# A change to a kernel

A Trainium2 kernel in raw Bass. Each change is traced through the code before it is run; then its result is given, and at the end why.

## The inputs

From the reference program:

~~~python
kernel_name = 'mk_gps_d1_gnn_r32_1caf4e'
~~~

The reference program's inputs, by name, type and shape:

~~~text
x: float32 [3125, 256]
src: int32 [50000]
dst: int32 [50000]
edge_attr_128: float32 [50000, 128]
L0_gnn_W_edge: float32 [128, 256]
L0_gnn_b_edge: float32 [256]
L0_gnn_W1: float32 [256, 256]
L0_gnn_b1: float32 [256]
L0_gnn_W2: float32 [256, 256]
L0_gnn_b2: float32 [256]
L0_gnn_eps: float32 []
L0_gnn_gamma: float32 [256]
L0_gnn_beta: float32 [256]
L0_mix_Wq: float32 [256, 256]
L0_mix_Wkv: float32 [512, 256]
L0_mix_Wproj: float32 [256, 256]
L0_mix_bproj: float32 [256]
L0_ffn_Wr: float32 [256, 8]
L0_ffn_br: float32 [8]
L0_ffn_ln_g: float32 [8, 256]
L0_ffn_ln_b: float32 [8, 256]
L0_ffn_W1: float32 [8, 256, 1024]
L0_ffn_b1: float32 [8, 1024]
L0_ffn_W2: float32 [8, 1024, 256]
L0_ffn_b2: float32 [8, 256]
~~~

## The kernel

This version passes the check below. Parts that the changes do not touch are left out, as marked.

~~~python
import concourse.bass as bass
from concourse import mybir
from contextlib import ExitStack
F32 = mybir.dt.float32
F32R = mybir.dt.float32r
I32 = mybir.dt.int32
ALU = mybir.AluOpType
ACT = mybir.ActivationFunctionType
AX = mybir.AxisListType
PE = mybir.EngineType.PE
# ... lines 11 to 16 stand in the diff
EXPERTS, HIDDEN = 8, 1024
HEAD_DIM = 32
HALVES = DIM // P
TILE = 125
TILES = NODES // TILE
CHUNK_TILES = 5
CHUNKS = TILES // CHUNK_TILES
GT = 6
GROUP = GT * P
GROUPS = -(-EDGES // GROUP)
TAIL = EDGES - (GROUPS - 1) * GROUP
# ... lines 28 to 32 left out
WINDOWS = -(-NODES // WINDOW)
COLS = 448
# ... lines 35 to 52 stand in the diff
STAGES = 4
LEAD = ((0,), (1, 2), (3, 4))
# ... lines 55 to 61 stand in the diff
    def __call__(self, ins):
# ... lines 63 to 65 left out
def build(nc, a, out):
    with ExitStack() as ctx:
        def sb(name, shape, dt=F32):
            return ctx.enter_context(nc.sbuf_tensor(name, shape, dt))
        def sem(name):
            return ctx.enter_context(nc.semaphore(name))
        node_table = nc.dram_tensor("node_table", [NODES, DIM], F32).ap()
        token_table = nc.dram_tensor("token_table", [NODES, DIM], F32).ap()
        split_table = nc.dram_tensor("split_table", [EXPERTS, P, 2 * W_COLS], F32).ap()
        def next_offset():
            return -(-nc.sbuf_base // 32) * 32
        hT_offset = next_offset()
# ... lines 78 to 80 left out
        work_offset = next_offset()
        work = sb("work", [P, 9216])
        wts_offset = next_offset()
        wts = sb("wts", [P, 10752])
        def view(t, lo, *dims):
            n = 1
            for d in dims:
                n *= d
            v = t[:, lo:lo + n]
            if len(dims) == 2:
                v = v.rearrange("p (a b) -> p a b", b=dims[1])
            if len(dims) == 3:
                v = v.rearrange("p (a b c) -> p a b c", b=dims[1], c=dims[2])
            return v
# ... lines 95 to 100 left out
        z1 = view(work, 0, 2, HALVES, COLS)
        y_cur = [view(work, o, HALVES, CHUNK_TILES * TILE) for o in (0, 1250, 5120, 6370, 7620)]
        ob = view(work, 6400, 2, 2 * CHUNK_TILES, P)
# ... lines 104 to 124 stand in the diff
        z_lo = nc.alloc_sbuf_tensor_at("z_lo", [P, 2, HALVES, COLS], F32R, offset=work_offset + 4 * 7168)
        early = wts[:, 5376:]
        dst_i = early[0:GROUPS, 0:GROUP].bitcast(I32)
# ... lines 128 to 163 left out
        ln_g = sb("ln_g", [P, EXPERTS, HALVES])
        ln_b = sb("ln_b", [P, EXPERTS, HALVES])
        iota_i = sb("iota_i", [P, P], I32)
        iota_f = sb("iota_f", [P, P])
        part_i = sb("part_i", [P, 1], I32)
        part_f = sb("part_f", [P, 1])
        ident = sb("ident", [P, P])
# ... lines 171 to 175 left out
        ek = sb("ek", [P, DIM])
# ... lines 177 to 184 stand in the diff
        attn_w = sb("attn_w", [P, HALVES, DIM])
        bn = sb("bn", [P, HALVES, COL_CHUNKS, 6])
# ... lines 187 to 191 left out
        ex = sb("ex", [P, 6, EXPERTS])
        exi = sb("exi", [P, EXPERTS], I32)
        tokid = sb("tokid", [P, TILES])
        tokid_i = sb("tokid_i", [P, TILES], I32)
# ... lines 196 to 207 stand in the diff
        eaT_out = pair01[:, :, 0:3 * P]
        numbers = bank[7][:, 3 * P:4 * P]
        x_in = [sem(f"x_in{c}") for c in range(CHUNKS)]
        consts_in = sem("consts_in")
# ... lines 212 to 226 left out
        pool_passed = sem("pool_passed")
# ... lines 228 to 245 left out
        eaT_ps = sem("eaT_ps")
# ... lines 247 to 268 left out
        ao_ps = sem("ao_ps")
# ... lines 270 to 311 left out
        lists_ready = sem("lists_ready")
        raw_in = [sem(f"raw_in{u}") for u in range(RAWS)]
# ... lines 314 to 344 stand in the diff
            return v.rearrange("q h (p k) -> q h k p", k=CHUNK_TILES)
# ... lines 346 to 357 left out
        def transpose_edges(pe, n, r, u, fresh=False, tiles=GT):
# ... lines 359 to 364 left out
        def embed_edges(pe, n, u, fresh=False):
# ... lines 366 to 386 left out
        def aggregate(pe, n, u, fresh=False):
# ... lines 388 to 397 left out
        def copy_edges(act, n, u, fresh, alone=0):
# ... lines 399 to 445 left out
        def add_window(dve, n, start, mixed, fresh=False):
# ... lines 447 to 471 left out
        def store_split(sp, i):
            e, lo = i // W_PIECES, i % W_PIECES * W_PIECE
            sp.wait_ge(raw_low, i + 1)
            sp.dma_start(split_table[e, :, lo:lo + W_PIECE], raw_hi[i % RAWS][:].bitcast(F32)).then_inc(split_stored[i % RAWS], 16)
            sp.dma_start(split_table[e, :, W_COLS + lo:W_COLS + lo + W_PIECE], raw_lo[i % RAWS][:].bitcast(F32)).then_inc(split_stored[i % RAWS], 16)
        def round_high(act, i):
            act.wait_ge(raw_in[i % RAWS], 16 * (i // RAWS + 1))
            if i >= RAWS:
                act.wait_ge(split_stored[i % RAWS], 32 * (i // RAWS))
            nc.scalar.copy(raw_hi[i % RAWS][:], raw[i % RAWS]).then_inc(raw_high, 1)
        def round_low(dve, i):
            dve.wait_ge(raw_high, i + 1)
            if i >= RAWS:
# ... lines 485 to 495 stand in the diff
                for d, s in node_rows(a["x"], xs[:, c * CHUNK_TILES:(c + 1) * CHUNK_TILES], c):
# ... lines 497 to 499 left out
            for name, t in (("dst", dst_i), ("src", src_i)):
# ... lines 501 to 503 left out
                sp.dma_start(t[GROUPS - 1:GROUPS, 0:TAIL], v[full:EDGES].unsqueeze(0)).then_inc(ids_in, 16)
# ... lines 505 to 520 left out
            loads = [(br[:], a["L0_ffn_br"].partition_broadcast(P))]
            for n, name in enumerate(("L0_gnn_b1", "L0_gnn_b2", "L0_gnn_gamma", "L0_gnn_beta", "L0_mix_bproj")):
                loads.append((cvec[:, n], a[name].rearrange("(h p) -> p h", p=P)))
# ... lines 524 to 529 stand in the diff
                for d, s in node_rows(node_table, table_stage[:, c % STAGES], c):
                    sp.dma_start(d, s).then_inc(rows_stored[c % STAGES], 16)
            for i in range(RAWS):
                load_raw(sp, i)
            for n in range(2, GROUPS - 1):
                load_edges(sp, n, n, n % 2, False)
                with nc.allow_non_contiguous_dma(reason="small columns of constants"):
                    for s, d in loads[2 * (n - 2):2 * (n - 1)]:
                        sp.dma_start(s, d).then_inc(consts_in, 16)
# ... lines 539 to 553 left out
            with sp.If(again > 0):
                with sp.Fori(0, WINDOWS) as w:
                    n0 = (w + 1) * GROUPS
                    with sp.Fori(0, GROUPS - 1) as g:
                        load_edges(sp, g, n0 + g + 1, 0, False)
                    load_tail(sp, n0 + GROUPS, 0)
# ... lines 560 to 568 stand in the diff
                    sp.dma_start(d, s).then_inc(x1_stored[c], 16)
            def store_tokens(c):
                sp.wait_ge(tk_ready, c + 1)
                for d, s in node_rows(token_table, xs[:, c * CHUNK_TILES:(c + 1) * CHUNK_TILES], c):
                    sp.dma_start(d, s).then_inc(tk_stored, 16)
            for c in range(CHUNKS - 2):
# ... lines 575 to 607 stand in the diff
        def _(pool):
# ... lines 609 to 646 left out
            with pool.If(again > 0):
                with pool.Fori(0, WINDOWS) as w:
                    with pool.Fori(0, GROUPS) as g:
# ... lines 650 to 657 left out
                        for j in range(GT):
                            pool.indirect_dma_start(out=xg[j // 2][:, j % 2], out_offset=None, in_=node_table,
                                                    in_offset=bass.IndirectOffsetOnAxis(ap=idx_cur[:, j:j + 1], axis=0)
# ... lines 661 to 667 left out
            pool.wait_ge(tk_stored, 32 * CHUNKS)
# ... lines 669 to 712 stand in the diff
        def _(pe):
# ... lines 714 to 790 left out
            def mix_context(t):
# ... lines 792 to 794 left out
                for h in range(HALVES):
                    last = nc.tensor.matmul(bank[7][:, h * (P + 2):h * (P + 2) + P + 1], k_t[0:TILE, h * P:(h + 1) * P],
                                            v_t[0:TILE, h, 0:P + 1], start=(t == 0 and h == 0), stop=(t == TILES - 1),
                                            skip_group_check=True)
                last.then_inc(mx_ctx, 1)
            def context_transpose():
                pe.wait_ge(ctx_masked, 4)
                pe.wait_ge(mx_qT, TILES)
                for h in range(HALVES):
                    last = nc.tensor.transpose(bank[6][:, h * P:(h + 1) * P], ctx_m[:, h], ident[:])
                last.then_inc(attn_w_ps, 1)
# ... lines 806 to 836 left out
            for n in range(GROUPS):
# ... lines 838 to 843 left out
                if n == 0:
                    pe.wait_ge(top_ready, 1)
                    nc.tensor.transpose(bank[6][0:1, 0:GROUPS], gstat[:, 1:2], ident[0:GROUPS, 0:GROUPS]).then_inc(top_T, 1)
# ... lines 847 to 850 left out
                if n < 2 * TILES:
                    if n % 2 == 0:
                        mix_kv(n // 2)
                    else:
                        mix_q(n // 2)
# ... lines 856 to 861 stand in the diff
# ... lines 862 to 864 left out
            with pe.If(again > 0):
# ... lines 866 to 868 left out
                nc.tensor.transpose(bank[4][:, GT * GROUPS:(GT + 1) * GROUPS], rel[:, 0:P], ident[0:GROUPS, 0:GROUPS]).then_inc(pass_T, 1)
# ... lines 870 to 944 left out
            nc.tensor.matmul(bank[1][:, 0:2 * LIST], zeros[:, 0:P], zeros[:, 0:2 * LIST], start=True, stop=False,
                             skip_group_check=True)
# ... lines 947 to 954 left out
            for c in range(CHUNKS):
# ... lines 956 to 1039 stand in the diff
        def _(act):
            act.dma_start(b_edge[:], a["L0_gnn_b_edge"].partition_broadcast(P)).then_inc(small_in, 16)
# ... lines 1042 to 1047 left out
            def normalise_x(r, chunks):
                lo, hi = chunks[0] * CHUNK_TILES, (chunks[-1] + 1) * CHUNK_TILES
# ... lines 1050 to 1119 left out
            for n in range(GROUPS):
# ... lines 1121 to 1137 left out
# ... lines 1138 to 1143 stand in the diff
                    act.wait_ge(weights_in, WEIGHT_DMAS * 16)
                    nc.scalar.copy(w1_hi[:], w1[:]).then_inc(w12_high, 1)
                if n == 6:
                    nc.scalar.copy(w2_hi[:], w2[:]).then_inc(w12_high, 1)
# ... lines 1148 to 1215 left out
            for c in range(CHUNKS):
                weigh_slots(c, c % 2, c < 2)
# ... lines 1218 to 1269 stand in the diff
        def _(dve):
# ... lines 1271 to 1559 left out
            R, S = rt[0:TILE], rs[0:TILE]
            for s, src in ((0, lg), (1, R[:, 3])):
# ... lines 1562 to 1565 left out
                if s == 1:
                    nc.vector.tensor_tensor(S[:, 2], S[:, 1], S[:, 0], ALU.subtract).then_inc(gate_in, 1)
# ... lines 1568 to 1571 left out
            nc.vector.tensor_tensor(R[:, 2], R[:, 0], R[:, 1], ALU.add).then_inc(cnt_ready, 1)
# ... lines 1573 to 1575 left out
            for e in range(EXPERTS):
                last = nc.vector.tensor_tensor_scan(R[:, 5, :, e], ones[0:TILE, 0:TILES], total[:, :, e], 0.0,
# ... lines 1578 to 1590 stand in the diff
# ... lines 1591 to 1593 left out
            nc.vector.tensor_tensor(S[:, 5], S[:, 3], S[:, 4], ALU.mult).then_inc(gate_ready, 1)
# ... lines 1595 to 1602 left out
            def mark_slots(c, u, fresh):
# ... lines 1604 to 1617 left out
                for s in range(2):
                    wide = [TILE, CHUNK_TILES, P]
                    nc.vector.tensor_tensor(ob[0:TILE, u, s * CHUNK_TILES:(s + 1) * CHUNK_TILES],
# ... lines 1621 to 1634 stand in the diff
            nc.vector.tensor_copy(tok_i[:], slot_f[:, 2]).then_inc(tok_ready, 1)
# ... lines 1636 to 1701 stand in the diff
        'L0_gnn_b2', 'L0_gnn_eps', 'L0_gnn_gamma', 'L0_gnn_beta', 'L0_mix_Wq', 'L0_mix_Wkv', 'L0_mix_Wproj',
        'L0_mix_bproj', 'L0_ffn_Wr', 'L0_ffn_br', 'L0_ffn_ln_g', 'L0_ffn_ln_b', 'L0_ffn_W1', 'L0_ffn_b1', 'L0_ffn_W2',
# ... lines 1704 to 1719 left out
~~~

## The check

Each version is built for the chip and then run in the instruction-level simulator with its race detector on. The run must end, and the outputs must be finite and agree with the reference within bounds. A version can fail by a data race, a semaphore race, a deadlock, NaN or inf, wrong values, a read of memory that it has not written, or a refusal by the build. The simulator fills memory that was never written with NaN and refuses most reads of bytes that still belong to an earlier tile.

## Change 1, to the kernel above

~~~diff
--- before.py
+++ after.py
@@ -11,6 +11,7 @@
 DVE = mybir.EngineType.DVE
 ACT_ENGINE = mybir.EngineType.Activation
 POOL = mybir.EngineType.Pool
+SP = mybir.EngineType.SP
 P = 128
 NODES, DIM = 3125, 256
 EDGES, EDGE_DIM = 50000, 128
@@ -35,18 +36,23 @@
 COL_CHUNKS = -(-NODES // COLS)
 NODES_PAD = COLS * COL_CHUNKS
 H_COLS = NODES_PAD + WINDOW
-SLOTS = (2 * NODES + EXPERTS * (P - 1)) // P
-LIST = P // 2
-MAIN = SLOTS - 4
-TOKS = 4
-YS = 4
+SUBS = 2
+BLOCK = SUBS * P
+BLOCKS = (2 * NODES + EXPERTS * (BLOCK - 1)) // BLOCK
+MAIN = BLOCKS - 5
+LIST = SUBS * BLOCKS
+HID_CHUNKS = HIDDEN // P
+HID_PAIRS = HID_CHUNKS // 2
+TOKS = 2 * SUBS
+YS = 2 * SUBS
+WUPS = 3
 W_COLS = HALVES * HIDDEN + HIDDEN // P * DIM
 W_PIECE = 512
 RAWS = 3
 STORE_LAG = 6
 W_PIECES = W_COLS // W_PIECE
 SPLITS = EXPERTS * W_PIECES
-CONST_DMAS = 10
+CONST_DMAS = 11
 WEIGHT_DMAS = 7
 SPLIT = 3
 XROWS = 2 * CHUNKS * EXPERTS
@@ -55,7 +61,7 @@
 FAR = 8192
 LN_EPS = 1e-5
 DMA_ROWS = 112
-assert TAIL <= P and GROUPS % 2 == 0 and SLOTS <= LIST and YS == TOKS and MAIN % TOKS == 0 and MAIN % 2 == 0 and CHUNKS % 2 == 1 and 2 * (TILES + COL_CHUNKS) + 2 == GROUPS == SPLITS + 2
+assert TAIL <= P and GROUPS % 2 == 0 and LIST <= P and CHUNKS % 2 == 1 and 2 * (TILES + COL_CHUNKS) + 2 == GROUPS == SPLITS + 2
 class Chain:
     def __init__(self, eng, sem, base=0):
         self.eng, self.sem, self.base, self.n = eng, sem, base, 0
@@ -104,21 +110,26 @@
         oa = view(work, 0, 2, 2 * CHUNK_TILES, P)
         rt = view(work, 0, 6, TILES, EXPERTS)
         oh = work[:, 5120:5120 + 4 * CHUNK_TILES * LIST].rearrange("p (u s t c) -> p u s t c", u=2, s=2, t=CHUNK_TILES)
-        tok = view(work, 0, TOKS, DIM)
-        xeT = view(work, 1024, 2, HALVES, P)
-        hid = view(work, 1536, 2, HIDDEN)
-        ys = view(work, 3584, YS, DIM)
+        tok = view(work, 1280, TOKS, DIM)
+        xeT = view(work, 2304, 2, HALVES, BLOCK)
+        ys = view(work, 5376, YS, DIM)
         raw = [wts[:, u * W_PIECE:(u + 1) * W_PIECE] for u in range(RAWS)]
         raw_hi = [nc.alloc_sbuf_tensor_at(f"raw_hi{u}", [P, W_PIECE], F32R, offset=wts_offset + 4 * (RAWS + u) * W_PIECE)
                   for u in range(RAWS)]
         raw_lo = [nc.alloc_sbuf_tensor_at(f"raw_lo{u}", [P, W_PIECE], F32R, offset=wts_offset + 4 * (2 * RAWS + u) * W_PIECE)
                   for u in range(RAWS)]
-        bias = view(wts, 5376, 2, HIDDEN + DIM)
-        wsplit = nc.alloc_sbuf_tensor_at("wsplit", [P, 2, 2 * W_COLS], F32R, offset=hT_offset)
-        xeT_hi = nc.alloc_sbuf_tensor_at("xeT_hi", [P, 2, HALVES, P], F32R, offset=work_offset + 4 * 5120)
-        xeT_lo = nc.alloc_sbuf_tensor_at("xeT_lo", [P, 2, HALVES, P], F32R, offset=work_offset + 4 * 5632)
-        hidT_hi = nc.alloc_sbuf_tensor_at("hidT_hi", [P, HIDDEN // P, P], F32R, offset=work_offset + 4 * 6144)
-        hidT_lo = nc.alloc_sbuf_tensor_at("hidT_lo", [P, HIDDEN // P, P], F32R, offset=work_offset + 4 * 7168)
+        b1_rows = wts[0:EXPERTS * HID_CHUNKS, 4608:4608 + P]
+        bias = view(wts, 0, 2, DIM)
+        hid = view(wts, 512, 2, HID_CHUNKS, BLOCK)
+        w_half = HALVES * HIDDEN
+        assert work_offset == hT_offset + 4 * 19200 and w_half == HIDDEN // P * DIM
+        wdown = nc.alloc_sbuf_tensor_at("wdown", [P, 2, 16384], F32R, offset=hT_offset)
+        wup = [nc.alloc_sbuf_tensor_at(f"wup{i}", [P, 2, w_half], F32R, offset=hT_offset + 4 * (i + 1) * 2 * w_half)
+               for i in range(WUPS)]
+        xe_hi = nc.alloc_sbuf_tensor_at("xe_hi", [P, 2, HALVES, BLOCK], F32R, offset=work_offset + 4 * 3328)
+        xe_lo = nc.alloc_sbuf_tensor_at("xe_lo", [P, 2, HALVES, BLOCK], F32R, offset=work_offset + 4 * 4352)
+        hid_lo = nc.alloc_sbuf_tensor_at("hid_lo", [P, 2, HID_CHUNKS, BLOCK], F32R, offset=wts_offset + 4 * 512)
+        hid_hi = nc.alloc_sbuf_tensor_at("hid_hi", [P, 2, HID_CHUNKS, BLOCK], F32R, offset=wts_offset + 4 * 4608)
         h_hi = nc.alloc_sbuf_tensor_at("h_hi", [P, 2, HALVES, COLS], F32R, offset=work_offset + 4 * 1792)
         h_lo = nc.alloc_sbuf_tensor_at("h_lo", [P, 2, HALVES, COLS], F32R, offset=work_offset + 4 * 3584)
         z_hi = nc.alloc_sbuf_tensor_at("z_hi", [P, 2, HALVES, COLS], F32R, offset=work_offset + 4 * 5376)
@@ -177,8 +188,6 @@
         k_t = sb("k_t", [P, DIM])
         v_t = sb("v_t", [P, HALVES, P + 2])
         eq = sb("eq", [P, HALVES, TILE])
-        rq = sb("rq", [P, HALVES, TILE])
-        rk = sb("rk", [P, DIM])
         ctxT = sb("ctxT", [P, HALVES, P])
         ctx_m = sb("ctx_m", [P, HALVES, P])
         ksum_m = sb("ksum_m", [P, HALVES, P])
@@ -196,12 +205,12 @@
         slot_f = sb("slot_f", [P, 3, LIST])
         tok_i = sb("tok_i", [P, LIST], I32)
         row_i = sb("row_i", [P, LIST], I32)
-        ej = sb("ej", [P, 2, SLOTS])
-        ej_i = sb("ej_i", [1, SLOTS + 8], I32)
+        ej = sb("ej", [1, BLOCKS, EXPERTS])
+        ej_f = sb("ej_f", [1, BLOCKS])
+        ej_i = sb("ej_i", [1, BLOCKS], I32)
+        b1T = sb("b1T", [P, EXPERTS, HID_CHUNKS])
         first_i = sb("first_i", [1, EXPERTS], I32)
         more_i = sb("more_i", [1, 1], I32)
-        tokc = sb("tokc", [P, TOKS], I32)
-        rowc = sb("rowc", [P, 2], I32)
         banks = ctx.enter_context(nc.psum_tensor("banks", [P, 8 * 512], F32))
         bank = [banks[:, i * 512:(i + 1) * 512] for i in range(8)]
         pair01 = banks[:, 0:2 * 512].rearrange("p (b c) -> p b c", b=2)
@@ -314,31 +323,31 @@
         raw_high = sem("raw_high")
         raw_low = sem("raw_low")
         split_stored = [sem(f"split_stored{u}") for u in range(RAWS)]
-        w_in = [sem(f"w_in{u}") for u in range(2)]
+        b1_ps = sem("b1_ps")
+        b1_ready = sem("b1_ready")
+        ej_ready = sem("ej_ready")
+        wup_in = [sem(f"wup_in{i}") for i in range(WUPS)]
+        wdown_in = [sem(f"wdown_in{u}") for u in range(2)]
         bias_in = [sem(f"bias_in{u}") for u in range(2)]
-        xe_hi = sem("xe_hi")
         w_ready = sem("w_ready")
-        cur_ready = sem("cur_ready")
         tok_in = [sem(f"tok_in{i}") for i in range(TOKS)]
         tok_T = sem("tok_T")
-        xeT_half = sem("xeT_half")
-        xeT_low = sem("xeT_low")
-        hidT_low = sem("hidT_low")
-        hidT_high = sem("hidT_high")
+        xe_half = sem("xe_half")
+        xe_high = sem("xe_high")
+        xe_low = sem("xe_low")
         hid_ps = sem("hid_ps")
-        hid_b = sem("hid_b")
         hid_g = sem("hid_g")
-        hidT_ps = sem("hidT_ps")
+        hid_high = sem("hid_high")
+        hid_low = sem("hid_low")
         y_ps = sem("y_ps")
         y_b = sem("y_b")
         y_w = sem("y_w")
-        row_ready = sem("row_ready")
         acc_in = sem("acc_in")
         block = ctx.enter_context(nc.Block())
         def by_half(b):
             return b[:, 0:HALVES * P].rearrange("p (h c) -> p h c", h=HALVES)[:, :, 0:TILE]
         def experts_of(engine, j, n):
-            return nc.values_load_multi_w_load_instructions(ej_i[0:1, bass.ds(j + 3, n)], engines=(engine,), min_val=0,
+            return nc.values_load_multi_w_load_instructions(ej_i[0:1, j:j + n], engines=(engine,), min_val=0,
                                                             max_val=EXPERTS - 1)[1]
         def by_fives(nodes, c):
             v = nodes[:, :, c * CHUNK_TILES * TILE:(c + 1) * CHUNK_TILES * TILE]
@@ -485,11 +494,15 @@
                 dve.wait_ge(split_stored[i % RAWS], 32 * (i // RAWS))
             nc.vector.tensor_tensor(raw_lo[i % RAWS][:], raw[i % RAWS], raw_hi[i % RAWS][:].bitcast(F32), ALU.subtract
                                     ).then_inc(raw_low, 1)
-        def load_weights(sp, e):
-            sp.dma_start(wsplit[:, e % 2].bitcast(F32), split_table[e]).then_inc(w_in[e % 2], 16)
-        def load_biases(sp, e):
-            sp.dma_start(bias[:, e % 2, 0:HIDDEN], a["L0_ffn_b1"][e].partition_broadcast(P)).then_inc(bias_in[e % 2], 16)
-            sp.dma_start(bias[:, e % 2, HIDDEN:HIDDEN + DIM], a["L0_ffn_b2"][e].partition_broadcast(P)).then_inc(bias_in[e % 2], 16)
+        def load_up(queue, j, e):
+            queue.dma_start(wup[j % WUPS][:].bitcast(F32).unsqueeze(1),
+                            split_table[bass.ds(e, 1)].rearrange("e p (s c) -> p e s c", s=2)[:, :, :, 0:w_half]
+                            ).then_inc(wup_in[j % WUPS], 16)
+        def load_down(sp, e):
+            sp.dma_start(wdown[:, e % 2, 0:2 * w_half].bitcast(F32).rearrange("p (s c) -> p s c", s=2),
+                         split_table[e].rearrange("p (s c) -> p s c", s=2)[:, :, w_half:2 * w_half]).then_inc(wdown_in[e % 2], 16)
+        def load_bias(sp, e):
+            sp.dma_start(bias[:, e % 2], a["L0_ffn_b2"][e].partition_broadcast(P)).then_inc(bias_in[e % 2], 16)
         @block.sync
         def _(sp):
             def load_x(c):
@@ -524,6 +537,7 @@
             for t, name in ((ln_g, "L0_ffn_ln_g"), (ln_b, "L0_ffn_ln_b")):
                 for h in range(HALVES):
                     loads.append((t[:, :, h], a[name][:, h * P:(h + 1) * P].rearrange("e p -> p e")))
+            loads.append((b1_rows, a["L0_ffn_b1"].rearrange("e (c p) -> (e c) p", p=P)))
             assert len(loads) == CONST_DMAS
             for c in range(CHUNKS):
                 sp.wait_ge(rows_ready, c + 1)
@@ -560,9 +574,6 @@
             with sp.Else():
                 sp.nop()
             sp.wait_ge(edges_done, 1)
-            load_biases(sp, 0)
-            sp.wait_ge(ao_ps, 2 * COL_CHUNKS)
-            load_biases(sp, 1)
             def store_x1(c):
                 sp.wait_ge(x1_ready, 3 * c + 3)
                 for d, s in node_rows(out, xs[:, c * CHUNK_TILES:(c + 1) * CHUNK_TILES], c):
@@ -575,33 +586,39 @@
                 store_x1(c)
             for u in range(RAWS):
                 sp.wait_ge(split_stored[u], 32 * len(range(u, SPLITS, RAWS)))
+            for e in range(2):
+                load_bias(sp, e)
             sp.wait_ge(y_first, 1)
             sp.wait_ge(y_sum, CHUNKS - 1)
-            load_weights(sp, 0)
+            load_down(sp, 0)
             for c in range(CHUNKS - 2, CHUNKS):
                 store_x1(c)
             for c in range(CHUNKS):
                 store_tokens(c)
             def weights_there(e):
-                sp.wait_ge(bias_in[e % 2], 32 * (e // 2 + 1))
-                sp.wait_ge(w_in[e % 2], 16 * (e // 2 + 1))
+                sp.wait_ge(bias_in[e % 2], 16 * (e // 2 + 1))
+                sp.wait_ge(wdown_in[e % 2], 16 * (e // 2 + 1))
                 sp.sem_inc(w_ready, 1)
+            sp.wait_ge(ej_ready, 1)
+            first = experts_of(SP, 0, WUPS)
+            for j in range(WUPS - 1):
+                load_up(sp, j, first[j])
             sp.wait_ge(tk_stored, 32 * CHUNKS)
-            for e in range(1, EXPERTS):
-                if e == 2:
-                    sp.wait_ge(lists_ready, 1)
-                if e >= 2:
-                    done = sp.value_load(first_i[0:1, e - 1:e], min_val=1, max_val=SLOTS)
-                    sp.wait_ge(y_b, done)
-                    load_biases(sp, e)
-                load_weights(sp, e)
-                if e == 1:
-                    weights_there(0)
+            sp.wait_ge(lists_ready, 1)
+            load_up(sp, WUPS - 1, first[WUPS - 1])
+            load_down(sp, 1)
+            for e in range(2):
                 weights_there(e)
-            sp.wait_ge(acc_in, 16 * MAIN)
+            for e in range(2, EXPERTS):
+                done = sp.value_load(first_i[0:1, e - 1:e], min_val=SUBS, max_val=SUBS * BLOCKS)
+                sp.wait_ge(y_b, done)
+                load_bias(sp, e)
+                load_down(sp, e)
+                weights_there(e)
             second = sp.value_load(more_i[0:1, 0:1], min_val=0, max_val=1)
+            sp.wait_ge(acc_in, 16 * SUBS * MAIN)
             with sp.If(second > 0):
-                sp.wait_ge(acc_in, 16 * SLOTS)
+                sp.wait_ge(acc_in, 16 * SUBS * BLOCKS)
             with sp.Else():
                 sp.nop()
         @block.gpsimd
@@ -669,44 +686,37 @@
             for c in range(CHUNKS):
                 pool.wait_ge(x1_stored[c], 32)
             pool.wait_ge(tok_ready, 1)
-            def fetch(j, r, u, fresh):
-                pool.wait_ge(tok_in[u], 16 * r)
-                nc.gpsimd.tensor_copy(tokc[:, u:u + 1], tok_i[:, bass.ds(j, 1)]).then_inc(cur_ready, 1)
-                pool.wait_ge(cur_ready, j + 1)
-                if not fresh:
-                    pool.wait_ge(tok_T, j - TOKS + 1)
-                pool.sem_inc(pool_passed, 1)
-                pool.indirect_dma_start(out=tok[:, u], out_offset=None, in_=token_table,
-                                        in_offset=bass.IndirectOffsetOnAxis(ap=tokc[:, u:u + 1], axis=0)
-                                        ).then_inc(tok_in[u], 16)
-            def put(j, u, b, fresh=False):
-                if not fresh:
-                    pool.wait_ge(acc_in, 16 * j)
-                nc.gpsimd.tensor_copy(rowc[:, u:u + 1], row_i[:, bass.ds(j, 1)]).then_inc(row_ready, 1)
-                pool.wait_ge(row_ready, j + 1)
-                pool.wait_ge(y_w, j + 1)
-                pool.sem_inc(pool_passed, 1)
-                pool.indirect_dma_start(out=out, out_offset=bass.IndirectOffsetOnAxis(ap=rowc[:, u:u + 1], axis=0),
-                                        in_=ys[:, b], in_offset=None, bounds_check=NODES - 1, oob_is_err=False,
-                                        compute_op=ALU.add).then_inc(acc_in, 16)
-            for k in range(TOKS):
-                fetch(k, 0, k, True)
+            def fetch(j):
+                if j >= 2:
+                    pool.wait_ge(tok_T, j - 1)
+                for i in range(SUBS * j, SUBS * (j + 1)):
+                    pool.indirect_dma_start(out=tok[:, i % TOKS], out_offset=None, in_=token_table,
+                                            in_offset=bass.IndirectOffsetOnAxis(ap=tok_i[:, i:i + 1], axis=0)
+                                            ).then_inc(tok_in[i % TOKS], 16)
+            def put(j):
+                if j >= 1:
+                    pool.wait_ge(acc_in, 16 * SUBS * j)
+                for i in range(SUBS * j, SUBS * (j + 1)):
+                    pool.wait_ge(y_w, i + 1)
+                    pool.indirect_dma_start(out=out, out_offset=bass.IndirectOffsetOnAxis(ap=row_i[:, i:i + 1], axis=0),
+                                            in_=ys[:, i % YS], in_offset=None, bounds_check=NODES - 1, oob_is_err=False,
+                                            compute_op=ALU.add).then_inc(acc_in, 16)
+            def blocks_of(j0, n):
+                for j in range(j0, j0 + n):
+                    if j + 2 < j0 + n:
+                        fetch(j + 2)
+                    if j > j0:
+                        put(j - 1)
+                put(j0 + n - 1)
+            fetch(0)
+            fetch(1)
             pool.wait_ge(lists_ready, 1)
-            for k in range(TOKS):
-                fetch(TOKS + k, 1, k, False)
-                put(k, k % 2, k, k == 0)
-            with pool.Fori(1, MAIN // TOKS - 1) as i:
-                for k in range(TOKS):
-                    fetch(TOKS * (i + 1) + k, i + 1, k, False)
-                    put(TOKS * i + k, k % 2, k)
-            for k in range(TOKS):
-                put(MAIN - TOKS + k, k % 2, k)
+            blocks_of(0, MAIN)
             second = pool.value_load(more_i[0:1, 0:1], min_val=0, max_val=1)
             with pool.If(second > 0):
-                for k in range(TOKS):
-                    fetch(MAIN + k, MAIN // TOKS, k, False)
-                for k in range(TOKS):
-                    put(MAIN + k, k % 2, k)
+                fetch(MAIN)
+                fetch(MAIN + 1)
+                blocks_of(MAIN, BLOCKS - MAIN)
             with pool.Else():
                 pool.nop()
         @block.tensor
@@ -856,6 +866,9 @@
                         mix_context(n // 2)
                 if n == 2 * TILES:
                     context_transpose()
+                    pe.wait_ge(consts_in, CONST_DMAS * 16)
+                    nc.tensor.transpose(bank[1][:, 3 * P:3 * P + EXPERTS * HID_CHUNKS], b1_rows,
+                                        ident[0:EXPERTS * HID_CHUNKS, 0:EXPERTS * HID_CHUNKS]).then_inc(b1_ps, 1)
                 if n >= DEN0 and (n - DEN0) % 2 == 0 and (n - DEN0) // 2 < COL_CHUNKS:
                     attn_den((n - DEN0) // 2)
                 if n >= DEN0 + 3 and (n - DEN0 - 3) % 2 == 0:
@@ -956,84 +969,67 @@
                 collect(c, c % 2)
             keep_busy(3, 14)
             pe.wait_ge(lists_ready, 1)
-            def slot_transpose(j, u, r, fresh):
-                pe.wait_ge(tok_in[u], 16 * (r + 1))
-                if not fresh:
-                    pe.wait_ge(xeT_half, 2 * j)
-                for k in range(HALVES):
-                    last = nc.tensor.transpose(bank[0][:, k * P:(k + 1) * P], tok[:, u, k * P:(k + 1) * P], ident[:])
+            def tokens_turned(j):
+                for s in range(SUBS):
+                    i = SUBS * j + s
+                    pe.wait_ge(tok_in[i % TOKS], 16 * (i // TOKS + 1))
+                if j >= 1:
+                    pe.wait_ge(xe_half, HALVES * j)
+                for s in range(SUBS):
+                    for k in range(HALVES):
+                        last = nc.tensor.transpose(bank[0][:, k * BLOCK + s * P:k * BLOCK + (s + 1) * P],
+                                                   tok[:, (SUBS * j + s) % TOKS, k * P:(k + 1) * P], ident[:])
                 last.then_inc(tok_T, 1)
-            def slot_up(j, u, e, fresh):
-                pe.wait_ge(xeT_low, j + 1)
+            def block_up(j):
+                u = j % 2
+                w = wup[j % WUPS]
+                pe.wait_ge(xe_low, j + 1)
+                pe.wait_ge(wup_in[j % WUPS], 16 * (j // WUPS + 1))
+                for q in range(HID_PAIRS):
+                    if j >= 1:
+                        pe.wait_ge(hid_g, HID_CHUNKS * (j - 1) + 2 * q + 2)
+                    for c in (2 * q, 2 * q + 1):
+                        for k in range(HALVES):
+                            cols = slice(k * HIDDEN + c * P, k * HIDDEN + (c + 1) * P)
+                            for m, (s, x) in enumerate(((0, xe_hi), (1, xe_hi), (0, xe_lo))):
+                                last = nc.tensor.matmul(bank[1 + q][:, (c % 2) * BLOCK:(c % 2 + 1) * BLOCK], w[:, s, cols], x[:, u, k],
+                                                        start=(k == 0 and m == 0), stop=(k == 1 and m == 2),
+                                                        skip_group_check=True)
+                    last.then_inc(hid_ps, 1)
+            def block_down(j, e):
+                u, par = j % 2, e % 2
                 pe.wait_ge(w_ready, e + 1)
-                par = e % 2
-                for c in range(2):
-                    if not fresh:
-                        pe.wait_ge(hid_b, 2 * (j - 1) + c + 1)
-                    w_set = wsplit[:, bass.ds(par, 1)].rearrange("p a c -> p (a c)")
-                    for k in range(HALVES):
-                        for m, (x, lo) in enumerate(((xeT_hi, 0), (xeT_hi, W_COLS), (xeT_lo, 0))):
-                            w = w_set[:, lo + k * HIDDEN + c * 512:lo + k * HIDDEN + (c + 1) * 512]
-                            last = nc.tensor.matmul(bank[1 + c][:], x[:, u, k], w,
-                                                    start=(k == 0 and m == 0), stop=(k == 1 and m == 2))
-                    last.then_inc(hid_ps, 1)
-            def slot_hidden_transpose(j, u, fresh):
-                for c in range(2):
-                    pe.wait_ge(hid_g, 2 * j + c + 1)
-                    if not fresh:
-                        pe.wait_ge(hidT_low, 2 * (j - 1) + c + 1)
-                    for k in range(4):
-                        last = nc.tensor.transpose(bank[3 + c][:, k * P:(k + 1) * P],
-                                                   hid[:, u, (4 * c + k) * P:(4 * c + k + 1) * P], ident[:])
-                    last.then_inc(hidT_ps, 1)
-            def slot_down(j, e, fresh):
-                par = e % 2
-                if not fresh:
-                    pe.wait_ge(y_b, j)
-                w_set = wsplit[:, bass.ds(par, 1)].rearrange("p a c -> p (a c)")
-                w_pair = wsplit[:, bass.ds(par, 1)].rearrange("p a (s c) -> p (a s) c", s=2)
-                y_pair = bank[5][:].rearrange("p (s c) -> p s c", s=2)
-                for k in range(HIDDEN // P):
-                    if k % 4 == 0:
-                        pe.wait_ge(hidT_low, 2 * j + k // 4 + 1)
-                    lo = HALVES * HIDDEN + k * DIM
-                    nc.tensor.matmul(y_pair, hidT_hi[:, k], w_pair[:, :, lo:lo + DIM], start=(k == 0), stop=False,
-                                     skip_group_check=True)
-                    last = nc.tensor.matmul(bank[5][:, 0:DIM], hidT_lo[:, k], w_set[:, lo:lo + DIM], start=False,
-                                            stop=(k == HIDDEN // P - 1), skip_group_check=True)
-                last.then_inc(y_ps, 1)
-            def slot_step(j, u, tok_u, r, e_here, e_next, fresh=False):
-                slot_hidden_transpose(j, u, fresh)
-                slot_up(j + 1, 1 - u, e_next, False)
-                slot_transpose(j + 2, tok_u, r, False)
-                slot_down(j, e_here, fresh)
-            def slots(j0, n):
-                fresh = j0 == 0
-                e0, e1 = experts_of(PE, j0, 2)
-                slot_transpose(j0, 0, j0 // TOKS, fresh)
-                slot_up(j0, 0, e0, fresh)
-                slot_transpose(j0 + 1, 1, j0 // TOKS, False)
-                slot_step(j0, 0, 2, j0 // TOKS, e0, e1, fresh)
-                if n > 4:
-                    with pe.Fori(0, (n - 4) // 4) as i:
-                        e = list(experts_of(PE, j0 + 4 * i + 1, 3))
-                        for k in range(4):
-                            if k == 2:
-                                e += experts_of(PE, j0 + 4 * i + 4, 2)
-                            slot_step(j0 + 4 * i + 1 + k, (k + 1) % 2, (k + 3) % TOKS, j0 // TOKS + i + (k + 3) // TOKS,
-                                      e[k], e[k + 1])
-                j = j0 + n - 3
-                e0, e1, e2 = experts_of(PE, j, 3)
-                slot_step(j, 1, TOKS - 1, (j0 + n) // TOKS - 1, e0, e1)
-                slot_hidden_transpose(j + 1, 0, False)
-                slot_up(j + 2, 1, e2, False)
-                slot_down(j + 1, e1, False)
-                slot_hidden_transpose(j + 2, 1, False)
-                slot_down(j + 2, e2, False)
-            slots(0, MAIN)
+                w_set = wdown[:, bass.ds(par, 1), 0:2 * w_half].rearrange("p a c -> p (a c)")
+                w_pair = wdown[:, bass.ds(par, 1), 0:2 * w_half].rearrange("p a (s c) -> p (a s) c", s=2)
+                for s in range(SUBS):
+                    b = bank[5 + s]
+                    if j >= 1:
+                        pe.wait_ge(y_b, SUBS * (j - 1) + s + 1)
+                    for k in range(HID_CHUNKS):
+                        if s == 0 and k % 2 == 0:
+                            pe.wait_ge(hid_low, HID_PAIRS * j + k // 2 + 1)
+                        cols = slice(s * P, (s + 1) * P)
+                        nc.tensor.matmul(b[:].rearrange("p (s c) -> p s c", s=2), hid_hi[:, u, k, cols],
+                                         w_pair[:, :, k * DIM:(k + 1) * DIM], start=(k == 0), stop=False, skip_group_check=True)
+                        last = nc.tensor.matmul(b[:, 0:DIM], hid_lo[:, u, k, cols], w_set[:, k * DIM:(k + 1) * DIM],
+                                                start=False, stop=(k == HID_CHUNKS - 1), skip_group_check=True)
+                    last.then_inc(y_ps, 1)
+            def blocks_of(j0, n):
+                tokens_turned(j0)
+                block_up(j0)
+                tokens_turned(j0 + 1)
+                for j in range(j0, j0 + n):
+                    if (j - j0) % 4 == 0:
+                        e = experts_of(PE, j, min(4, j0 + n - j))
+                    if j + 1 < j0 + n:
+                        block_up(j + 1)
+                    if j + 2 < j0 + n:
+                        tokens_turned(j + 2)
+                    block_down(j, e[(j - j0) % 4])
+            blocks_of(0, MAIN)
             second = pe.value_load(more_i[0:1, 0:1], min_val=0, max_val=1)
             with pe.If(second > 0):
-                slots(MAIN, SLOTS - MAIN)
+                blocks_of(MAIN, BLOCKS - MAIN)
             with pe.Else():
                 pe.nop()
         @block.scalar
@@ -1138,6 +1134,9 @@
                 if n == 2 * TILES:
                     act.wait_ge(consts_in, CONST_DMAS * 16)
                     copy_context()
+                    act.wait_ge(b1_ps, 1)
+                    nc.scalar.copy(b1T[:].rearrange("p e c -> p (e c)"), bank[1][:, 3 * P:3 * P + EXPERTS * HID_CHUNKS]
+                                   ).then_inc(b1_ready, 1)
                 if n >= 2:
                     round_high(act, n - 2)
                 if n == 4:
@@ -1218,52 +1217,62 @@
             nc.scalar.preload_act_table(ACT.Gelu)
             act.wait_ge(tk_ready, CHUNKS)
             act.wait_ge(lists_ready, 1)
-            def slot_gelu(j, u):
-                for c in range(2):
-                    s = hid[:, u, c * 512:(c + 1) * 512]
-                    act.wait_ge(hid_b, 2 * j + c + 1)
-                    nc.scalar.activation(s, s, ACT.Gelu).then_inc(hid_g, 1)
-            def slot_copy(j, fresh):
-                for c in range(2):
-                    act.wait_ge(hidT_ps, 2 * j + c + 1)
-                    if not fresh:
-                        act.wait_ge(y_ps, j)
-                    nc.scalar.copy(hidT_hi[:, 4 * c:4 * c + 4], bank[3 + c][:].rearrange("p (k c) -> p k c", k=4)
-                                   ).then_inc(hidT_high, 1)
-            def slot_high(j, u, fresh):
-                act.wait_ge(xeT_half, 2 * j + 2)
-                if not fresh:
-                    act.wait_ge(hid_ps, 2 * (j - 1))
-                nc.scalar.copy(xeT_hi[:, u], xeT[:, u]).then_inc(xe_hi, 1)
-            def slot_weigh(j, b):
-                act.wait_ge(y_b, j + 1)
-                nc.scalar.activation(ys[:, b], ys[:, b], ACT.Identity, scale=slot_f[:, 1, bass.ds(j, 1)]).then_inc(y_w, 1)
-            def slot_step(j, u, b, fresh=False):
-                slot_copy(j, fresh)
-                slot_gelu(j + 1, 1 - u)
-                slot_high(j + 2, u, False)
-                slot_weigh(j, b)
-            def slots(j0, n):
-                fresh = j0 == 0
-                slot_high(j0, 0, fresh)
-                slot_gelu(j0, 0)
-                slot_high(j0 + 1, 1, fresh)
-                slot_step(j0, 0, 0, fresh)
-                if n > 4:
-                    with act.Fori(0, (n - 4) // 4) as i:
-                        for k in range(4):
-                            slot_step(j0 + 4 * i + 1 + k, (k + 1) % 2, (k + 1) % YS)
-                j = j0 + n - 3
-                slot_step(j, 1, 1)
-                slot_copy(j + 1, False)
-                slot_gelu(j + 2, 1)
-                slot_weigh(j + 1, 2)
-                slot_copy(j + 2, False)
-                slot_weigh(j + 2, 3)
-            slots(0, MAIN)
+            act.wait_ge(b1_ready, 1)
+            for u in range(RAWS):
+                act.wait_ge(split_stored[u], 32 * len(range(u, SPLITS, RAWS)))
+            def tokens_high(j):
+                act.wait_ge(xe_half, HALVES * (j + 1))
+                if j >= 2:
+                    act.wait_ge(hid_ps, HID_PAIRS * (j - 1))
+                nc.scalar.copy(xe_hi[:, j % 2], xeT[:, j % 2]).then_inc(xe_high, 1)
+            def hidden_gelu(j, e):
+                u = j % 2
+                def high(q):
+                    act.wait_ge(hid_g, HID_CHUNKS * j + 2 * q + 2)
+                    nc.scalar.copy(hid_hi[:, u, 2 * q:2 * q + 2], hid[:, u, 2 * q:2 * q + 2]).then_inc(hid_high, 1)
+                if j >= 2:
+                    act.wait_ge(y_ps, SUBS * (j - 1))
+                for q in range(HID_PAIRS):
+                    act.wait_ge(hid_ps, HID_PAIRS * j + q + 1)
+                    for c in (2 * q, 2 * q + 1):
+                        nc.scalar.activation(hid[:, u, c], bank[1 + q][:, (c % 2) * BLOCK:(c % 2 + 1) * BLOCK], ACT.Gelu,
+                                             bias=b1T[:, bass.ds(e, 1), c]).then_inc(hid_g, 1)
+                    if q >= 1:
+                        high(q - 1)
+                high(HID_PAIRS - 1)
+            def next_up(j, e):
+                act.wait_ge(hid_ps, HID_PAIRS * (j - WUPS + 1))
+                load_up(act, j, e)
+            def weigh(j):
+                for i in range(SUBS * j, SUBS * (j + 1)):
+                    act.wait_ge(y_b, i + 1)
+                    nc.scalar.activation(ys[:, i % YS], ys[:, i % YS], ACT.Identity, scale=slot_f[:, 1, i:i + 1]).then_inc(y_w, 1)
+            def blocks_of(j0, n):
+                end, e = j0 + n, {}
+                def experts(j, m):
+                    e.update(zip(range(j, j + m), experts_of(ACT_ENGINE, j, m)))
+                experts(j0, WUPS + 1)
+                if j0 > 0:
+                    for j in range(j0, j0 + WUPS):
+                        next_up(j, e[j])
+                tokens_high(j0)
+                hidden_gelu(j0, e[j0])
+                next_up(j0 + WUPS, e[j0 + WUPS])
+                tokens_high(j0 + 1)
+                for j in range(j0, end):
+                    if j + WUPS + 1 < end:
+                        experts(j + WUPS + 1, 1)
+                    if j + 1 < end:
+                        hidden_gelu(j + 1, e[j + 1])
+                    if j + WUPS + 1 < end:
+                        next_up(j + WUPS + 1, e[j + WUPS + 1])
+                    if j + 2 < end:
+                        tokens_high(j + 2)
+                    weigh(j)
+            blocks_of(0, MAIN)
             second = act.value_load(more_i[0:1, 0:1], min_val=0, max_val=1)
             with act.If(second > 0):
-                slots(MAIN, SLOTS - MAIN)
+                blocks_of(MAIN, BLOCKS - MAIN)
             with act.Else():
                 act.nop()
         @block.vector
@@ -1578,13 +1587,13 @@
                                                     ALU.mult, ALU.add)
             step(last)
             X = ex[0:TILE]
-            step(nc.vector.tensor_scalar(X[:, 2], R[:, 5, TILES - 1], float(P - 1), float(P), ALU.add, ALU.max))
+            step(nc.vector.tensor_scalar(X[:, 2], R[:, 5, TILES - 1], float(BLOCK - 1), float(BLOCK), ALU.add, ALU.max))
             step(nc.vector.tensor_copy(exi[0:TILE], X[:, 2]))
-            step(nc.vector.tensor_scalar(exi[0:TILE], exi[0:TILE], 7, None, ALU.logical_shift_right))
+            step(nc.vector.tensor_scalar(exi[0:TILE], exi[0:TILE], 8, None, ALU.logical_shift_right))
             step(nc.vector.tensor_copy(X[:, 3], exi[0:TILE]))
             step(nc.vector.tensor_tensor_scan(X[:, 4], ones[0:TILE, 0:EXPERTS], X[:, 3], 0.0, ALU.mult, ALU.add))
             step(nc.vector.tensor_tensor(X[:, 5], X[:, 4], X[:, 3], ALU.subtract))
-            step(nc.vector.tensor_scalar(X[:, 2], X[:, 5], float(P), None, ALU.mult))
+            step(nc.vector.tensor_scalar(X[:, 2], X[:, 5], float(BLOCK), None, ALU.mult))
             step(nc.vector.tensor_tensor(R[:, 5], R[:, 5], total, ALU.subtract))
             step(nc.vector.tensor_tensor(R[:, 5], R[:, 5], rank, ALU.add))
             step(nc.vector.tensor_tensor(R[:, 5], R[:, 5], by_e(X[:, 2]), ALU.add))
@@ -1621,14 +1630,19 @@
                                             iota_f[0:TILE].unsqueeze(1).to_broadcast(wide),
                                             S[:, 8 + s, ts_].unsqueeze(2).to_broadcast(wide), ALU.is_equal
                                             ).then_inc(ob_ready, 1)
+            def place_blocks():
+                wide = [1, BLOCKS, EXPERTS]
+                step(nc.vector.tensor_tensor(ej[:], iota_f[0:1, 0:BLOCKS].unsqueeze(2).to_broadcast(wide),
+                                             ex[0:1, 5].unsqueeze(1).to_broadcast(wide), ALU.is_ge))
+                step(nc.vector.tensor_reduce(ej_f[:], ej[:], AX.X, ALU.add))
+                step(nc.vector.tensor_scalar(ej_i[:], ej_f[:], 1.0, None, ALU.subtract))
+                step(nc.vector.tensor_scalar(first_i[:], ex[0:1, 5], float(SUBS), None, ALU.mult))
+                nc.vector.tensor_scalar(more_i[:], ex[0:1, 4, EXPERTS - 1:EXPERTS], float(MAIN), None, ALU.is_gt
+                                        ).then_inc(ej_ready, 1)
             for c in range(CHUNKS):
                 mark_slots(c, c % 2, c < 2)
-            for e in range(1, EXPERTS):
-                step(nc.vector.scalar_tensor_tensor(out=ej[0:1, 0], in0=iota_f[0:1, 0:SLOTS], scalar=ex[0:1, 5, e:e + 1],
-                                                    in1=ej[0:1, 0], op0=ALU.is_ge, op1=ALU.add))
-            step(nc.vector.tensor_copy(ej_i[:, 3:3 + SLOTS], ej[0:1, 0]))
-            step(nc.vector.tensor_copy(first_i[:], ex[0:1, 5]))
-            step(nc.vector.tensor_scalar(more_i[:], ex[0:1, 4, EXPERTS - 1:EXPERTS], float(MAIN), None, ALU.is_gt))
+                if c == 1:
+                    place_blocks()
             dve.wait_ge(list_step, CHUNKS)
             step(nc.vector.tensor_copy(slot_f[:, 0:2], bank[1][:, 0:2 * LIST].rearrange("p (a s) -> p a s", a=2)))
             step(nc.vector.tensor_scalar(slot_f[:, 2], slot_f[:, 0], 1.0, 0.0, ALU.subtract, ALU.max))
@@ -1636,66 +1650,51 @@
             step(nc.vector.tensor_scalar(slot_f[:, 0], slot_f[:, 0], 0.0, part_f[:], ALU.is_equal, ALU.mult))
             step(nc.vector.tensor_tensor(slot_f[:, 0], slot_f[:, 0], slot_f[:, 2], ALU.add))
             nc.vector.tensor_copy(row_i[:], slot_f[:, 0]).then_inc(lists_ready, 1)
-            def slot_scale(j, u, e, fresh):
+            def tokens_scaled(j, e):
+                u = j % 2
                 dve.wait_ge(tok_T, j + 1)
-                if not fresh:
-                    dve.wait_ge(xeT_low, j - 1)
+                if j >= 2:
+                    dve.wait_ge(hid_ps, HID_PAIRS * (j - 1))
                 for k in range(HALVES):
-                    g = ln_g[:, bass.ds(e, 1), k]
-                    b = ln_b[:, bass.ds(e, 1), k]
-                    nc.vector.tensor_scalar(xeT[:, u, k], bank[0][:, k * P:(k + 1) * P], g, b, ALU.mult, ALU.add
-                                            ).then_inc(xeT_half, 1)
-            def slot_bias(j, u, e, fresh):
-                for c in range(2):
-                    dve.wait_ge(hid_ps, 2 * j + c + 1)
-                    if not fresh:
-                        dve.wait_ge(hidT_ps, 2 * (j - 1))
-                    b1 = bias[:, bass.ds(e % 2, 1), c * 512:(c + 1) * 512].rearrange("p a c -> p (a c)")
-                    nc.vector.tensor_tensor(hid[:, u, c * 512:(c + 1) * 512], bank[1 + c][:], b1, ALU.add).then_inc(hid_b, 1)
-            def slot_copy(j, fresh):
-                for c in range(2):
-                    dve.wait_ge(hidT_high, 2 * j + c + 1)
-                    if not fresh:
-                        dve.wait_ge(y_ps, j)
-                    nc.vector.tensor_tensor(hidT_lo[:, 4 * c:4 * c + 4], bank[3 + c][:].rearrange("p (k c) -> p k c", k=4),
-                                            hidT_hi[:, 4 * c:4 * c + 4].bitcast(F32), ALU.subtract).then_inc(hidT_low, 1)
-            def slot_low(j, u, fresh):
-                dve.wait_ge(xe_hi, j + 1)
-                if not fresh:
-                    dve.wait_ge(hid_ps, 2 * (j - 1))
-                nc.vector.tensor_tensor(xeT_lo[:, u], xeT[:, u], xeT_hi[:, u].bitcast(F32), ALU.subtract).then_inc(xeT_low, 1)
-            def slot_out(j, e):
-                dve.wait_ge(y_ps, j + 1)
-                if j >= YS:
-                    dve.wait_ge(row_ready, j - YS + 2)
-                b2 = bias[:, bass.ds(e % 2, 1), HIDDEN:HIDDEN + DIM].rearrange("p a c -> p (a c)")
-                step(nc.vector.tensor_tensor(ys[:, j % YS], bank[5][:, 0:DIM], b2, ALU.add))
-                nc.vector.tensor_tensor(ys[:, j % YS], bank[5][:, DIM:2 * DIM], ys[:, j % YS], ALU.add).then_inc(y_b, 1)
-            def slots(j0, n):
-                fresh, end, e = j0 == 0, j0 + n, {}
+                    nc.vector.tensor_scalar(xeT[:, u, k], bank[0][:, k * BLOCK:(k + 1) * BLOCK], ln_g[:, bass.ds(e, 1), k],
+                                            ln_b[:, bass.ds(e, 1), k], ALU.mult, ALU.add).then_inc(xe_half, 1)
+                dve.wait_ge(xe_high, j + 1)
+                nc.vector.tensor_tensor(xe_lo[:, u], xeT[:, u], xe_hi[:, u].bitcast(F32), ALU.subtract).then_inc(xe_low, 1)
+            def hidden_low(j):
+                u = j % 2
+                for q in range(HID_PAIRS):
+                    dve.wait_ge(hid_high, HID_PAIRS * j + q + 1)
+                    nc.vector.tensor_tensor(hid_lo[:, u, 2 * q:2 * q + 2], hid[:, u, 2 * q:2 * q + 2],
+                                            hid_hi[:, u, 2 * q:2 * q + 2].bitcast(F32), ALU.subtract).then_inc(hid_low, 1)
+            def block_out(j, e):
+                if j >= 2:
+                    dve.wait_ge(acc_in, 16 * SUBS * (j - 1))
+                b2 = bias[:, bass.ds(e % 2, 1)].rearrange("p a c -> p (a c)")
+                for s in range(SUBS):
+                    i = SUBS * j + s
+                    dve.wait_ge(y_ps, i + 1)
+                    step(nc.vector.tensor_tensor(ys[:, i % YS], bank[5 + s][:, 0:DIM], b2, ALU.add))
+                    nc.vector.tensor_tensor(ys[:, i % YS], bank[5 + s][:, DIM:2 * DIM], ys[:, i % YS], ALU.add).then_inc(y_b, 1)
+            def blocks_of(j0, n):
+                end, e = j0 + n, {}
                 def experts(j, m):
                     e.update(zip(range(j, j + m), experts_of(DVE, j, m)))
                 experts(j0, 3)
-                for k in range(2):
-                    slot_scale(j0 + k, k, e[j0 + k], fresh)
-                    slot_low(j0 + k, k, fresh)
-                    if k == 0:
-                        slot_bias(j0, 0, e[j0], fresh)
+                tokens_scaled(j0, e[j0])
+                hidden_low(j0)
+                tokens_scaled(j0 + 1, e[j0 + 1])
                 for j in range(j0, end):
-                    u = (j - j0) % 2
-                    slot_copy(j, fresh and j == j0)
                     if j + 1 < end:
-                        slot_bias(j + 1, 1 - u, e[j + 1], False)
+                        hidden_low(j + 1)
                     if j + 2 < end:
-                        slot_scale(j + 2, u, e[j + 2], False)
-                        slot_low(j + 2, u, False)
-                    slot_out(j, e[j])
-                    if u == 0 and j + 3 < end:
-                        experts(j + 3, min(2, end - j - 3))
-            slots(0, MAIN)
+                        tokens_scaled(j + 2, e[j + 2])
+                    if j + 3 < end:
+                        experts(j + 3, 1)
+                    block_out(j, e[j])
+            blocks_of(0, MAIN)
             second = dve.value_load(more_i[0:1, 0:1], min_val=0, max_val=1)
             with dve.If(second > 0):
-                slots(MAIN, SLOTS - MAIN)
+                blocks_of(MAIN, BLOCKS - MAIN)
             with dve.Else():
                 dve.nop()
 _INS = ['x', 'src', 'dst', 'edge_attr_128', 'L0_gnn_W_edge', 'L0_gnn_b_edge', 'L0_gnn_W1', 'L0_gnn_b1', 'L0_gnn_W2',
~~~

### Trace

1. The hunks, in order.
- Constants: `SUBS`=2, `BLOCK`=256, `BLOCKS`=(6250+2040)//256=32, `MAIN`=27, `LIST`=64, `TOKS`=`YS`=4, `WUPS`=3, `CONST_DMAS`=11.
- Assert shortened.
- Views: `tok`, `xeT`, `ys` move in `work`; `b1_rows`, `bias`, `hid` in `wts`; new F32R tensors `wdown`, `wup[0..2]`, `xe_hi`, `xe_lo`, `hid_lo`, `hid_hi`.
- `rq`, `rk`, `tokc`, `rowc` dropped; `ej`, `ej_f`, `ej_i`, `b1T` reshaped or new.
- Semaphores renamed; `b1_ps`, `b1_ready`, `ej_ready`, `wup_in`, `wdown_in` new.
- `experts_of` takes a static slice; `load_up`, `load_down`, `load_bias` new.
- SP: one more constant load, new weight sequence.
- Pool: `fetch` and `put` per block of two slots, `acc_in`.
- PE: b1 transpose into `bank[1]`; block loop on banks 0, 1 to 4, 5 and 6.
- ACT: `b1T` copy, Gelu from PSUM, `next_up` DMAs.
- DVE: counts in units of 256, `place_blocks`, block loop.

2. Layout, in words. In `work`: `tok` 1280..2304, `xeT` 2304..3328, `xe_hi` 3328..4352, `xe_lo` 4352..5376, `ys` 5376..6400, disjoint. In `wts`: `bias` 0..512, `hid` 512..4608, `hid_hi` 4608..8704, inside 10752. `hid_lo` lies on `hid`. From `hT_offset`: `wdown[:,0]` uses 0..4096, `wup` 4096..8192, 8192..12288, 12288..16384, `wdown[:,1]` 16384..20480, which is `work` 0..1280 given the assert of 19200. The declared extent 32768 words ends 13568 past `work_offset`, within `work` plus `wts` (19968). The used ranges do not collide. Lines 78 to 80, which decide the assert, are left out.

3. Is the new constant loaded? The loop takes `loads[2*(n-2):2*(n-1)]`; index 10 goes out at n=7, and `GROUPS`=66. `consts_in` reaches 176, matching the waits on it. `b1_rows` (4608..4736) sits after `raw_lo[2]`, which ends at 9·512=4608, and before `early` at 5376. Its transpose at n=50 writes `bank[1]` columns 384..448, outside `eaT_out` (columns 0..384) but in the same bank. The Trainium skill, "PSUM — Partial Sum Buffer", states that two engines in one bank and quadrant collide even on disjoint columns. ACT reads after `b1_ps`; the waits that hold the next `transpose_edges` into `pair01` are left out, so this stays open.

4. Old occupants under the new loads. `load_bias` writes `wts` 0..512, formerly `raw[0]`; it follows `split_stored[u]` at full count, and those stores follow `raw_low`, the last reader of `raw`. ACT repeats these waits before writing `hid` over `raw` and `raw_hi`. `load_down(sp, 1)` overwrites `work` 0..1280 (`rt`, `oa`) after `lists_ready`, which DVE raises after `list_step` reaches 5. Pool's `fetch(0)` writes `tok` inside `oa` (0..2560) after `tok_ready`, also behind `list_step`. `load_up` 0 and 1 follow `y_sum` and `ej_ready`; the readers of that range, counted from `hT_offset`, are left out.

5. Index lists. `ej_f` counts experts whose start is ≤ j, and `ej_i` is that minus 1; expert 0 starts at 0, every expert has at least one block through the max with 256, so values run 0..7. `first_i` holds start·2, at least 2 from index 1. For e=2, SP waits `y_b` ≥ 2·start of expert 1, meaning every slot of expert 0 has read `bias[:,0]` and bank data built from `wdown[:,0]`. `place_blocks` runs before `lists_ready` on DVE, whose queue is FIFO, and SP, PE and ACT read `ej_i` after `lists_ready` or `ej_ready`; DVE itself reads it behind the wait of its own `step`. Closed.

6. PE, ACT, DVE pipeline, run by hand.
- `tokens_turned(1)` waits `xe_half` ≥ 2, both reads of `bank[0]` by `tokens_scaled(0)`.
- `block_up(1)`, q=0 waits `hid_g` ≥ 2, q=3 waits ≥ 8: the Gelu reads of `bank[1+q]`. In one bank, c=2q finishes its six matmuls before c=2q+1 starts, so the second `start` clears bits only of a finished group.
- `hidden_gelu(2)` rewrites `hid[:,0]` after `y_ps` ≥ 2, the last read of `hid_lo[:,0]` and `hid_hi[:,0]`. `hidden_low` writes `hid_lo` element for element onto its own input, after `hid_high`.
- `next_up(3)` waits `hid_ps` ≥ 4, releasing `wup[0]`. In the main part the last `next_up` is 26; the second part issues 27, 28, 29, 30, then 31. `wup_in[0]` for j=27 needs 160: loads 0,3,…,27 are ten.
- `tokens_scaled(2)` waits `tok_T` ≥ 3 and `hid_ps` ≥ 4; PE order is `block_up(1)`, `tokens_turned(2)`, `block_down(0)`, and none needs `y_b` from a later block. No cycle appears.
- `block_down`: the 512-column matmul with `start=(k==0)` covers the bank, the 256-column one accumulates. Sound.

7. Pool `fetch`. `fetch(2)` waits `tok_T` ≥ 1 before refilling `tok[:,0:2]`. The removed `tok_in[u]` wait is covered: `tok_T`=1 follows PE's wait `tok_in[0..1]` ≥ 16. One DMA per semaphore is in flight.

8. Pool `put`. The old `put` waited `acc_in` ≥ 16·j before every scatter, so one accumulating DMA was in flight. The new one waits once per block: `put(0)` issues i=0 after `y_w` ≥ 1, then i=1 after `y_w` ≥ 2, with no `acc_in` wait between. Both have `out=out` with `compute_op=ALU.add`. Does anything order them? The Trainium skill, "DMA: Bandwidth & Descriptors", says two DMAs on one queue are not ordered, and that an accumulate beside another access of the same bytes loses writes unless the earlier semaphore is awaited. `y_w` comes from ACT and says nothing of DMA i=0. Are the bytes disjoint? Both slots of a block belong to one expert, and a token takes two different experts, so filled rows differ. For empty slots `row_i` is `is_equal(slot_f[:,0], 0)·part_f + slot_f[:,2]`; whether `part_f` and `slot_f[:,2]` were shifted out of bounds at line 1635 is left out. If not shifted, an empty slot on partition p names row p, and a block whose two slots both hold padding on p, or whose first slot holds token p, touches row p twice. With about 781 tokens per expert, the fourth block holds some 13 tokens, so both its slots are mostly padding. If shifted past `bounds_check`, those rows are skipped. In either case the declared destination of both DMAs is the whole of `out`, and disjointness rests on run-time indices alone.

9. Waits on `acc_in`. Values are 32·j. With `put(j)` gated on 32·j, at most two DMAs share the semaphore and 32·(j+1) needs both complete. DVE's `block_out(2)` waits 32; `put(1)` cannot increment before 32 is reached. SP's 864 and 1024 are full counts. No partial value is awaited, so no semaphore race arises here.

10. Legality. Gelu takes a PSUM input and a register-offset bias of shape [P,1], as the weights of `ln_g` show in form; its fp32 dtype is aligned. `load_up` is fp32 to fp32 through `bitcast`, no cast, legal from SP or ACT. `hid` is fp32 written by ACT, and PE reads only the names `hid_hi`, `hid_lo`, written by ACT and DVE first. Register demand of the fully unrolled `experts_of` calls cannot be totalled from the printed lines.

11. Weighing. Counts, layout and pipeline waits close. The one removed ordering is in step 8: two read-modify-write DMAs on `out` in flight from block 0 on, on every schedule, with no semaphore between them. The `bank[1]` access of step 3 would come earlier, is only possible, and is the same kind of failure. A refusal over registers or the assert is a lesser risk. The forecast is a data race, with a pass plausible if the rows prove disjoint.

Verdict before the run: it fails with a data race (chance of passing: 40 in 100).

### Result

The version failed with a data race.

~~~text
PsumBankConflict: PSUM bank conflict (core 0): Activation READ(banks) and the earlier PE WRITE(banks) both use PSUM bank 1, partitions 0-31, and nothing orders them: the earlier instruction is PE instruction #1547 and engine Activation is only synchronized with PE instructions through #1541.
Prior Instruction I-5065 :  PE Matmult out=[dt.float32@banks_set+768:[[4096, 128], [1, 128]]] in=[dt.float32@ident_set:[[128, 128], [1, 128]], dt.float32@work_set+640:[[9216, 128], [1, 128]]] start_tensor_calc=True stop_tensor_calc=True is_transpose=True tile_size=(128, 128) tile_position=(0, 0)  update:S[eaT_ps]++1
Current Instruction I-12230 : ACT TensorCopy wait:S[b1_ps]>=1 out=[dt.float32@b1T_set:[[64, 128], [1, 64]]] in=[dt.float32@banks_set+896:[[4096, 128], [1, 64]]]  update:S[b1_ready]++1
~~~

## Trying a fix

Step 3 left this open. PE #1547 (`eaT_ps`, `banks` offset 768, `bank[1]` column 256) precedes the `b1T` copy at 896; `b1_ps` synchronizes Activation only through #1541. PE must await `b1_ready` before refilling `pair01`; immediately after the added transpose protects every later bank 1 write.

~~~diff
--- before.py
+++ after.py
@@ -870,4 +870,5 @@
                     nc.tensor.transpose(bank[1][:, 3 * P:3 * P + EXPERTS * HID_CHUNKS], b1_rows,
                                         ident[0:EXPERTS * HID_CHUNKS, 0:EXPERTS * HID_CHUNKS]).then_inc(b1_ps, 1)
+                    pe.wait_ge(b1_ready, 1)
                 if n >= DEN0 and (n - DEN0) % 2 == 0 and (n - DEN0) // 2 < COL_CHUNKS:
                     attn_den((n - DEN0) // 2)
~~~

The wait puts the copy ahead of the next edge transposes. It should not deadlock: at the copy, Activation had been synchronized with PE only through #1541, so nothing it awaited earlier needs a later PE instruction. The larger risk is a second fault not reached before, above all the two unordered accumulating scatters of one block in `put`, or a bank use in left-out lines. A pass is somewhat more likely than not. Chance of passing: 60 in 100.

The patched version passed the check.

The pass confirms that ordering PE's later `bank[1]` writes after the `b1T` copy removes the reported conflict, and no second fault showed. It does not prove the paired scatters in `put` safe, and the patched version was not run on a chip. The patch cures the fault: all later PE writes wait for `b1_ready`. It gives up the overlap of the `b1T` copy with the next PE instructions.

## Why change 1 failed

The rule comes from the Trainium skill, "PSUM — Partial Sum Buffer": two engines in one bank and quadrant collide even on disjoint columns. The edge transposes also stand in the passing kernel; it had no `b1T` copy out of `bank[1]` between two groups. The waits pairing them with `copy_edges` are left out. On a chip an overlap in time raises `PSUM_COLLISION` and can corrupt `b1T` (not run).

The trace in hindsight. The right outcome came by a wrong cause. Step 3 named the real access, bank and rule, but left it open on left-out waits; `b1_ready` is new in the change, and no PE line of the failing version awaits it. Steps 8 and 11 decided the forecast on the paired scatters in `put`; the patched version keeps them and the check accepts them, which settles nothing about the chip.

Step 11 is false twice. "is only possible": the `bank[1]` conflict is the reported failure. "in flight ... on every schedule": the scatters are merely unordered; the first may finish before the second issues. Step 8 is false on line 1635: that line is printed, it is the `tok_i` copy that raises `tok_ready`, and it shifts nothing; only the value of `part_f` is left out. Step 2 equates `wdown[:,1]` with `work` 0..1280, but only its last 1280 words lie there; words 16384..19200 lie before `work_offset`. Steps 2, 4 and 8 rested on left-out lines. The assert, `hT` reuse and register doubts are settled for the check.

To carry over. When a change borrows free columns of a PSUM bank that TensorE keeps writing in a loop, check that TensorE's next write to that bank is ordered against the new reader, not only that the reader waits for its own producer. Disjoint columns do not separate two engines within a bank and quadrant.
